# A change to a kernel

A Trainium2 kernel in Tile. Each change is traced through the code before it is run; then its result is given, and at the end why.

## The inputs

From the reference program:

~~~python
kernel_name = 'mk_gnn_preln_d1_gnn_r8_fca230'
_drawn_inputs = setup_inputs
def setup_inputs(seed: int=0):
    np.random.seed(seed)
    _w = jnp.asarray
    def _rec_inputs():
        import jax
        import jax.numpy as jnp
        _gk = jax.random.key(seed)
        x = -0.000202 + 1 * jax.random.normal(jax.random.fold_in(_gk, 1), (6250, 64), jnp.float32)
        _s = jax.random.randint(jax.random.fold_in(_gk, 2), (100000,), 0, 6250, jnp.int32)
        _d = jax.random.randint(jax.random.fold_in(_gk, 3), (100000,), 0, 6250, jnp.int32)
        _loop = jnp.arange(6250, dtype=jnp.int32)
        src = jnp.concatenate([_s, _d, _loop])
        dst = jnp.concatenate([_d, _s, _loop])
        _o = jnp.argsort(dst, stable=True)
        src = src[_o]
        dst = dst[_o]
        edge_attr_64 = -5.16925e-05 + 1.00005 * jax.random.normal(jax.random.fold_in(_gk, 11), (206250, 64), jnp.float32)
        return (x, src, dst, edge_attr_64)
    x, src, dst, edge_attr_64 = _rec_inputs()
    def _L0_gnn_setup():
        import jax, jax.numpy as jnp
        import numpy as np
        N_NODES = 12500
        N_EDGES = 200000
        D = 64
        key = jax.random.key(seed)
        ks = jax.random.split(key, 7)
        x = jax.random.normal(ks[0], (N_NODES, D), dtype=jnp.float32)
        edge_index = jax.random.randint(ks[1], (2, N_EDGES), 0, N_NODES, dtype=jnp.int64)
        edge_attr = jax.random.normal(ks[2], (N_EDGES, D), dtype=jnp.float32)
        s = 1.0 / np.sqrt(D)
        W1 = jax.random.normal(ks[3], (D, D), dtype=jnp.float32) * s
        b1 = jnp.zeros((D,), dtype=jnp.float32)
        W2 = jax.random.normal(ks[4], (D, D), dtype=jnp.float32) * s
        b2 = jnp.zeros((D,), dtype=jnp.float32)
        return {'x': x, 'edge_index': edge_index, 'edge_attr': edge_attr, 'W1': W1, 'b1': b1, 'W2': W2, 'b2': b2}
    _L0_gnn_all = _L0_gnn_setup()
    _L0_gnn_in = {k: v for k, v in _L0_gnn_all.items() if k in ('W1', 'b1', 'W2', 'b2')}
    del _L0_gnn_all
    return {'x': x, 'src': src, 'dst': dst, 'edge_attr_64': edge_attr_64, 'L0_gnn_W1': _L0_gnn_in['W1'], 'L0_gnn_b1': _L0_gnn_in['b1'], 'L0_gnn_W2': _L0_gnn_in['W2'], 'L0_gnn_b2': _L0_gnn_in['b2']}
def setup_inputs(seed=0):
    import zlib
    import numpy as np
    out = dict(_drawn_inputs(seed))
    spreads = {'L0_gnn_b1': (0.0, 0.8), 'L0_gnn_b2': (0.0, 0.8)}
    factors = {}
    for name, (base, spread) in spreads.items():
        noise = np.random.default_rng([zlib.crc32(name.encode()), seed]).standard_normal(out[name].shape)
        drawn = base * np.exp(spread * noise) if base else spread * noise
        out[name] = jnp.asarray(drawn.astype(out[name].dtype))
    for name, factor in factors.items():
        out[name] = (out[name] * factor).astype(out[name].dtype)
    return out
~~~

## The kernel

This version passes the check below. Parts that the changes do not touch are left out, as marked.

~~~python
from contextlib import ExitStack
import concourse.bass as bass
import concourse.tile as tile
from concourse import mybir
from concourse.bass import ds
from concourse.masks import make_identity
from concourse._compat import with_exitstack
F32 = mybir.dt.float32
I32 = mybir.dt.int32
I16 = mybir.dt.int16
BF16 = mybir.dt.bfloat16
F16 = mybir.dt.float16
AF = mybir.ActivationFunctionType
ALU = mybir.AluOpType
AX = mybir.AxisListType
DVE = mybir.EngineType.DVE
N, E, D = 6250, 206250, 64
P = 128
G = 6
GE = P * G
NG = E // GE
TE = E - NG * GE
TP, TG = 71, 6
assert TP * TG == TE
TJ = 3
TD = TJ * P - (TE - P)
C = NG * G
CT = TJ + 1
CP = C + G
W = 32
WB = 512
R = 4
NB = N // (P * R)
TN = N - NB * P * R
EPS = 1e-5
AB = 4
RV = 2
H = 3
PP, RR = 128, 49
NP = PP * RR
assert (PP - 1) * RR < N <= NP
LASTR = N - (PP - 1) * RR
PARTS, BB = 24, 2
S = 32
J = P // S
assert PARTS * BB == RR - 1 and PP == P and PARTS % J == 0
Q = PARTS * S // P
XH = 25
CUTS = [0, 13, 25, 37, 49]
assert CUTS[-1] == RR and XH in CUTS
RAW = 3
F0 = 5
SETS = 3
RG = 2 * SETS
HEAD, PAIR = 2 * RG - 1, 4 * RG - 3
SINGLES, DOUBLES = 3, 11
assert F0 + SINGLES * HEAD + DOUBLES * PAIR == NG + 1 and SETS == 3
GROUPS, RATES = [], []
g = F0
for h in range(SINGLES + 2 * DOUBLES):
    last = h >= SINGLES and (h - SINGLES) % 2
    GROUPS += [(g, g + 1), (g + 2,), (g + 3, g + 4)]
    g += 5
    GROUPS += [(g, g + 1), (g + 2,), (g + 3, g + 4)] if last else [(g, g + 1), (g + 2, g + 3), (g + 4, g + 5)]
    g += 5 if last else 6
    RATES += [4 if last else 5] * 2 * SETS
KS = len(GROUPS)
KD = KS // 2
WHOLE = [gs[0] for gs in GROUPS if len(gs) == 1]
NCH = KS // SETS
CC = SETS * 2 * H
BIAS, STEP, AMONG = 4096, 512, 1024
QW = Q // 2
PLACED = [0, 2, 6, 22, 38, NCH]
RING, AHEAD, EAS = 11, 9, 4
UP, FINE = 2.0 ** 12, 2.0 ** 11
HALF_LAST = 2.0 ** -24 * (1 + 2.0 ** -9)
NUDGE, ODD = 0.12 * 2.0 ** -12, 0.35 * 2.0 ** -12
CHECKS = [NG // 4, NG // 2, 3 * NG // 4, NG - 12]
READY = [min(NG, -(-E * P * R * (c + 1) // (N * GE)) + 1) for c in range(NB)]
# ... lines 81 to 95 left out
):
    nc = tc.nc
    ctx.enter_context(tc.manual_schedule())
    const = ctx.enter_context(tc.tile_pool(name="const", bufs=1))
    work = ctx.enter_context(tc.tile_pool(name="work", bufs=2))
    rank = ctx.enter_context(tc.tile_pool(name="rank", bufs=2))
    dram = ctx.enter_context(tc.tile_pool(name="dram", bufs=1, space=bass.MemoryType.DRAM))
    psum = ctx.enter_context(tc.tile_pool(name="psum", bufs=2, space=bass.MemoryType.PSUM))
    src_sb = const.tile([P, CP], I32, name="src_sb")
    dst_sb = const.tile([P, CP], I32, name="dst_sb")
    FIRST = (F0 + HEAD) * G
    nc.sync.dma_start(out=src_sb[:, :FIRST], in_=src_main[:, :FIRST])
    ln_stack = ExitStack()
    lnp = ln_stack.enter_context(tc.tile_pool(name="ln", bufs=2))
    assert (PP - 1) * RR + XH <= N
    xs = [lnp.tile([PP, n, D], F32, name=f"x{i}", bufs=1) for i, n in enumerate((XH, RR - XH))]
    def x_rows(r, n):
        i = r // XH
        return xs[i][:, r - i * XH:r - i * XH + n]
    eps_sb = const.tile([P, 1], F32, name="eps_sb")
    nc.vector.memset(eps_sb, EPS)
    def x_load(eng, p0, p1, r0, r1, n0):
        i = r0 // XH
        eng.dma_start(out=xs[i][p0:p1, r0 - i * XH:r1 - i * XH].rearrange("p r d -> p (r d)"),
                      in_=bass.AP(tensor=x.tensor, offset=x.offset + n0 * D,
                                  ap=[[RR * D, p1 - p0], [1, (r1 - r0) * D]]))
# ... lines 122 to 127 left out
    nc.sync.dma_start(out=dst_sb[:, :C], in_=dst_main)
    nc.sync.dma_start(out=src_sb[:, FIRST:C], in_=src_main[:, FIRST:])
    warm = const.tile([P, 1], F32, name="warm")
    nc.scalar.activation(warm, eps_sb, AF.Sqrt)
    def tail_load(t_sb, tail):
        flat = tail.rearrange("p j -> (p j)")
        nc.sync.dma_start(out=t_sb[:, CP - CT:CP - 1], in_=flat[:TJ * P].rearrange("(p j) -> p j", j=TJ))
        nc.sync.dma_start(out=t_sb[:, CP - 1:], in_=flat[TE - P:].rearrange("(p j) -> p j", j=1))
    nc.vector.memset(src_sb[:, C:CP - CT], 0.0)
    nc.vector.memset(dst_sb[:, C:CP - CT], 0.0)
    w1_sb = const.tile([P, D], F32, name="w1_sb")
    w2_sb = const.tile([P, D], F32, name="w2_sb")
    b1_sb = const.tile([P, 1], F32, name="b1_sb")
    b2_sb = const.tile([P, D], F32, name="b2_sb")
    ident = lnp.tile([P, P], F32, name="ident", bufs=1)
    make_identity(nc, ident)
    slots = const.tile([P, W], F32, name="slots")
    nc.gpsimd.iota(slots, pattern=[[1, W]], base=1, channel_multiplier=0,
                   allow_small_or_imprecise_dtypes=True)
    ones = const.tile([P, P], F32, name="ones")
    nc.vector.memset(ones, 1.0)
    from0 = const.tile([P, S, H], F16, name="from0")
    nc.gpsimd.iota(from0, pattern=[[1, S], [0, H]], base=AMONG, channel_multiplier=0, allow_small_or_imprecise_dtypes=True)
    ident_b = const.tile([P, P], BF16, name="ident_b")
    nc.vector.tensor_copy(ident_b, ident)
    from_b = const.tile([P, PARTS, H], F16, name="from_b")
    nc.gpsimd.iota(from_b, pattern=[[1, PARTS], [0, H]], base=BIAS // STEP, channel_multiplier=0,
                   allow_small_or_imprecise_dtypes=True)
    ident_h = const.tile([P, P], F16, name="ident_h")
    nc.vector.tensor_copy(ident_h, ident)
    ones_b = const.tile([P, P], F16, name="ones_b")
    nc.vector.memset(ones_b, 1.0)
    weigh_high = const.tile([P, P], F16, name="weigh_high")
    weigh_sign = const.tile([P, P], F16, name="weigh_sign")
    weigh_last = const.tile([P, P], F16, name="weigh_last")
    for t, by in ((weigh_high, FINE), (weigh_sign, 2 * FINE), (weigh_last, -FINE * HALF_LAST)):
        nc.vector.tensor_scalar_mul(t, ident, by)
    upper = const.tile([P, P], F16, name="upper")
    nc.gpsimd.affine_select(out=upper, in_=ones_b, compare_op=ALU.is_gt, fill=0.0, base=0,
                            pattern=[[1, P]], channel_multiplier=-1)
    nc.vector.scalar_tensor_tensor(upper, ident_h, float(AMONG), upper, op0=ALU.mult, op1=ALU.add)
    ids = const.tile([P, Q], F32, name="ids")
    for j in range(J):
        nc.gpsimd.iota(ids[j * S:(j + 1) * S], pattern=[[STEP * J, Q]], base=BIAS + STEP * j + AMONG,
                       channel_multiplier=1, allow_small_or_imprecise_dtypes=True)
    quarter = const.tile([P, 1], F32, name="quarter")
    for j in range(J):
        nc.vector.memset(quarter[j * S:(j + 1) * S], float(j))
    nodes_of = const.tile([P, BB + 1], F32, name="nodes_of")
    nc.gpsimd.iota(nodes_of, pattern=[[PP, BB + 1]], base=1, channel_multiplier=1, allow_small_or_imprecise_dtypes=True)
    hp = const.tile([PP, RR, 2, D], F16, name="hp")
    h_rows = dram.tile([NP, D], F32, name="h_rows")
    z = const.tile([P, N + W], F32, name="z")
    zero = const.tile([P, 1], F32, name="zero")
    nc.vector.memset(zero, 0.0)
    nc.vector.memset(z[:D, N:], 0.0)
    eas = [const.tile([P, 2, G, D], F32, name=f"ea{i}") for i in range(EAS)]
    xgs = [const.tile([P, 2, H, D], F32, name=f"xg{i}") for i in range(RING)]
    RAWS = (F0 + 1) // 2
    set_of = {g: (k, i) for k, gs in enumerate(GROUPS) for i, g in enumerate(gs)}
    set_of.update((g, (g // 2 - RAWS, g % 2)) for g in range(F0))
    def ring(ts, g):
        k, i = set_of[g]
        return ts[(k + RAWS) % len(ts)][:, i]
    raws = {}
    def rows_of(g):
        if g >= F0:
            return ring(xgs, g)
        if g not in raws:
            raws[g] = lnp.tile([P, G, D], F32, name="xr", bufs=F0)
        return raws[g]
    def attr_load(ea, g):
        if g < NG:
            nc.sync.dma_start(out=ea.rearrange("p j d -> p (j d)"),
                              in_=edge_attr[g * GE:(g + 1) * GE, :].rearrange("(p j) d -> p (j d)", j=G))
        else:
            nc.sync.dma_start(out=ea[:, G - CT:G - 1].rearrange("p j d -> p (j d)"),
                              in_=edge_attr[C * P:(C + TJ) * P, :].rearrange("(p j) d -> p (j d)", j=TJ))
            nc.sync.dma_start(out=ea[:, G - 1, :], in_=edge_attr[E - P:, :])
    beats, paces = [], []
    beat = mybir.DependencyInfo(mybir.DependencyClass.Sync, mybir.DependencyReason.ANTI)
    gathers = [0]
    def gather(xg, idx, n, rows, behind=()):
        for j in range(n):
            it = nc.gpsimd.indirect_dma_start(
                out=xg[:, j, :], out_offset=None, in_=rows[:, :],
                in_offset=bass.IndirectOffsetOnAxis(ap=idx[:, j:j + 1], axis=0))
            gathers[0] += 1
            if gathers[0] % 2 == 0:
                for _ in range(8):
                    nc.gpsimd.engine_nop()
            if j >= n - len(behind):
                tc.add_manual_dep(it.ins, behind[j - n + len(behind)].ins.name, beat, reason="pace")
    def first_col(g):
        return 0 if g < NG else G - CT
    def pool_cols(g):
        return G if g < F0 else 0 if g in WHOLE else G - H
    def fetch(g, behind=()):
        lo, hi = first_col(g), pool_cols(g)
        if hi:
            gather(rows_of(g)[:, lo:], src_sb[:, g * G + lo:g * G + hi], hi - lo, x if g < RAW else h_rows, behind[lo:])
    def load(g, behind=()):
        attr_load(ring(eas, g), g)
        fetch(g, behind)
    def attr_set(k):
        gs = GROUPS[k]
        if len(gs) == 2 and gs[1] < NG:
            g = gs[0]
            nc.sync.dma_start(out=eas[(k + RAWS) % EAS].rearrange("p g j d -> p g (j d)"),
                              in_=edge_attr[g * GE:(g + 2) * GE, :].rearrange("(g p j) d -> p g (j d)", g=2, j=G))
        else:
            for g in gs:
                attr_load(ring(eas, g), g)
    pending = [(g, j) for k in range(AHEAD, KS) for g in GROUPS[k] for j in range(first_col(g), pool_cols(g))]
    gates = [0, 0]
    def fetch_next(k, behind):
        rate = RATES[min(k + AHEAD, KS - 1)]
        gates[0] += rate
        if pending and gates[0] >= 5 * (gates[1] + 1):
            gates[1] += 1
            assert k < set_of[pending[0][0]][0] < k + RING
            g, j = pending.pop(0)
            gather(rows_of(g)[:, j:], src_sb[:, g * G + j:], 1, h_rows, [behind])
    for g in range(RAW):
        load(g)
    tail_load(dst_sb, dst_tail)
    tail_load(src_sb, src_tail)
    part = const.tile([P, NCH, CC], F16, name="part")
    node = const.tile([P, NCH, CC], F16, name="node")
    assert PARTS <= S
    assert 3 * CC * max(to - c for c, to in zip(PLACED, PLACED[1:])) <= 2 * WB
    def in_all(t, n):
        return t[:, :n].unsqueeze(1).to_broadcast([P, RG, n, H])
    def over(t, n):
        return t.rearrange("p (g j) -> p g j", j=H).unsqueeze(2).to_broadcast([P, RG, n, H])
    def stretches(t_sb, c0, c1):
        wide = c0 >= 2 * SINGLES
        n, size, chunks = ((c1 - c0) // 4, PAIR, 4) if wide else ((c1 - c0) // 2, HEAD, 2)
        assert n * chunks == c1 - c0 and (wide or c1 <= 2 * SINGLES)
        g0 = GROUPS[c0 * SETS][0]
        t = t_sb[:, g0 * G:(g0 + n * size) * G].rearrange("p (e g j) -> p e g j", g=size, j=G)
        parts = []
        for w in range(chunks):
            a = GROUPS[(c0 + w) * SETS][0] - g0
            if len(GROUPS[(c0 + w) * SETS + 1]) == 1:
                parts += [(t[:, :, a:a + 2, G - H:], w, slice(0, 2)),
                          (t[:, :, a + 2:a + 3].rearrange("p e o (g j) -> p e (o g) j", j=H), w, slice(2, 4)),
                          (t[:, :, a + 3:a + 5, G - H:], w, slice(4, RG))]
            else:
                parts += [(t[:, :, a:a + RG, G - H:], w, slice(0, RG))]
        return chunks, parts
    def places(c0, c1):
        n = c1 - c0
        held = [work.tile([P, WB], F32, name="ow").bitcast(I16) for _ in range(2)]
        def at(i):
            return held[i // 3][:, i % 3 * n * CC:][:, :n * CC].rearrange("p (c s) -> p c s", s=CC)
        own, off, row, second, third = at(0), at(1), at(3), at(4), at(5).bitcast(F16)
        chunks, parts = stretches(src_sb, c0, c1)
        for src, w, gs in parts:
            nc.vector.tensor_copy(own.rearrange("p c s -> p (c s)")
                                  .rearrange("p (e w g j) -> p e w g j", w=chunks, g=RG, j=H)[:, :, w, gs], src)
            yield
        nc.vector.tensor_scalar(row, own, 1.0 / RR, 0.5 / RR + 0.5, op0=ALU.mult, op1=ALU.add)
        yield
        nc.vector.scalar_tensor_tensor(off, row, float(-RR), own, op0=ALU.mult, op1=ALU.add)
        yield
        it = nc.vector.tensor_scalar(second, off, 1.0 / PARTS, (RR + 0.5) / PARTS - 0.5, op0=ALU.mult, op1=ALU.add)
        if c0 == 2:
            paces.append(it)
        yield
        nc.vector.scalar_tensor_tensor(node[:, c0:c1], second, float(PP), row, op0=ALU.mult, op1=ALU.add)
        yield
        nc.vector.tensor_scalar(third, second, float(BB), quarter[:, 0:1], op0=ALU.is_equal, op1=ALU.mult)
        yield
        nc.vector.scalar_tensor_tensor(off, second, float(-PARTS), off, op0=ALU.mult, op1=ALU.add)
        yield
        it = nc.vector.scalar_tensor_tensor(part[:, c0:c1], off, float(RR + BIAS // STEP), third, op0=ALU.add, op1=ALU.add)
        if c0 == 2:
            paces.append(it)
    spot_rows = dram.tile([NCH * CC, P], BF16, name="spot_rows")
    made = {}
    ats, marks, holds, ranks, spot_i = {}, {}, {}, {}, {}
    def rank_at(c):
        ats[c] = rank.tile([P, RG, PARTS, H], F16, name="at")
        nc.vector.tensor_tensor(ats[c], over(part[:, c], PARTS), in_all(from_b, PARTS), ALU.is_equal)
    def rank_count(c):
        ps = psum.tile([P, RG, PARTS, H], F32, name="rows", bufs=1)
        at = ats[c]
        nc.tensor.matmul(ps, upper, at, start=True, stop=False)
        for d in range(1, H):
            last = nc.tensor.matmul(ps[:, :, :, d:], ones_b, at[:, :, :, :H - d], start=False, stop=(d == H - 1))
        if c < 3:
            beats.append(last)
        made[c] = ps
    def rank_of(c):
        ranks[c] = rank.tile([P, CC], F16, name="rank_of")
        with nc.allow_low_precision("a rank and AMONG make a whole number below 2048"):
            nc.vector.tensor_reduce(ranks[c].rearrange("p (g j) -> p g j", j=H),
                                    made.pop(c).rearrange("p g m j -> p g j m"), AX.X, ALU.max)
        yield
        spot_i[c] = rank.tile([P, CC], I16, name="spot_i")
        it = nc.vector.scalar_tensor_tensor(spot_i[c], part[:, c], float(STEP), ranks[c], op0=ALU.mult, op1=ALU.add)
        if c == 0:
            paces.append(it)
    mark_rows = [const.tile([P, RG, S, H], F16, name=f"marks{i}") for i in range(2)]
    for t in mark_rows:
        nc.vector.memset(t, 0.0)
    def rank_marks(c):
        marks[c] = mark_rows[c % 2]
        nc.vector.tensor_tensor(marks[c][:, :, :PARTS], ats.pop(c), over(node[:, c], PARTS), ALU.mult)
    def rank_holds(c):
        holds[c] = rank.tile([P, RG, S, H], F16, name="holds", bufs=1)
        it = nc.vector.tensor_tensor(holds[c], over(ranks[c], S), in_all(from0, S), ALU.is_equal)
        if c == 0:
            paces.append(it)
    def rank_fits(c):
        rk = ranks.pop(c).rearrange("p (g j) -> p g j", j=H)
        pieces = ((0, 2, G - H), (2, 4, 0), (4, RG, G - H)) if len(GROUPS[c * SETS + 1]) == 1 else ((0, RG, G - H),)
        for u, to, c0 in pieces:
            g = GROUPS[c * SETS + u // 2][0]
            if c0:
                mine = slot[:, g * G:(g + to - u) * G].rearrange("p (g j) -> p g j", j=G)[:, :, c0:]
            else:
                mine = slot[:, g * G:(g + 1) * G].rearrange("p (g j) -> p g j", j=H)
            nc.vector.scalar_tensor_tensor(mine, rk[:, u:to], float(AMONG + S), mine, op0=ALU.is_lt, op1=ALU.mult)
            yield
    def rank_turn(c):
        turned = psum.tile([CC, P], BF16, name="rows", bufs=1)
        nc.tensor.transpose(turned, spot_i.pop(c).bitcast(BF16), ident_b)
        made[c] = turned
    def rank_turned(c):
        turned = made.pop(c)
        sp = rank.tile([CC, P], BF16, name="sp")
        nc.scalar.copy(sp, turned)
        nc.sync.dma_start(out=spot_rows[c * CC:(c + 1) * CC, :], in_=sp)
    lines = {}
    def source(c):
        n = RG // 2
        ps = psum.tile([n * S, 2, n * S], F32, name="rows", bufs=1)
        mk, oh = marks.pop(c), holds.pop(c)
        for u in range(2):
            for t in range(H):
                row = lambda a: a[:, u * n:(u + 1) * n, :, t].rearrange("p g s -> p (g s)")
                last = nc.tensor.matmul(ps[:, u], row(mk), row(oh), start=(t == 0), stop=(t == H - 1))
        if c < 2:
            beats.append(last)
        made[c] = ps
    def sourced(c):
        ps, n = made.pop(c), RG // 2
        col = rank.tile([PARTS, RG * S], I16, name="source")
        for i in range(n):
# ... lines 379 to 381 left out
        if not odd:
            lines[e] = dram.tile([SETS, PARTS, 4 * S], I16, name="source_row", bufs=3)
        u = odd * RG
        for to in (4, 6) if not odd else (8, 12):
            d, v, n = u // 4, u % 4 * S, (to - u) * S
            nc.sync.dma_start(out=lines[e][d, :, v:v + n], in_=col[:, (u - odd * RG) * S:][:, :n])
            u = to
    half_banks = [psum.tile([P, 512], F32, name=f"half{i}", bufs=1) for i in range(3)]
    pick_banks = [[psum.tile([P, 512], F32, name=f"pick{i}{j}", bufs=1) for j in range(2)] for i in range(2)]
# ... lines 391 to 393 left out
    def next_turn():
        turns_made[0] += 1
        return turns[turns_made[0] % 4]
    def ln_head(r, n):
        xv = x_rows(r, n)
        s = lnp.tile([PP, n], F32, name="ln_s")
        nc.vector.tensor_reduce(s, xv, AX.X, ALU.add)
        nc.vector.tensor_scalar_mul(s, s, 1.0 / D)
        nc.vector.tensor_tensor(xv, xv, s.unsqueeze(2).to_broadcast([PP, n, D]), ALU.subtract)
        sq = lnp.tile([PP, n, D], F32, name="ln_sq")
        nc.scalar.activation(sq, xv, AF.Square)
        return r, n, sq
    def ln_var(r, n, sq):
        v = lnp.tile([PP, n], F32, name="ln_v")
        nc.vector.tensor_reduce(v, sq, AX.X, ALU.add)
        nc.scalar.activation(v, v, AF.Sqrt, bias=eps_sb[:PP], scale=1.0 / D)
        return r, n, v
    def ln_rows(r, n, v):
        h = x_rows(r, n)
        nc.vector.reciprocal(v, v)
        nc.vector.tensor_scalar_mul(v, v, UP)
        nc.vector.scalar_tensor_tensor(h, h, 0.0, v.unsqueeze(2).to_broadcast([PP, n, D]),
                                       op0=ALU.max, op1=ALU.mult)
        nc.sync.dma_start(
            out=h_rows.rearrange("(p r) d -> p r d", r=RR)[:, r:r + n].rearrange("p r d -> p (r d)"),
            in_=h.rearrange("p r d -> p (r d)"),
        )
        return r, n, h
    turned_rows = []
    def ln_turn(r, m, h):
        for i in range(0, m, 4):
            n = min(4, m - i)
            pt = next_turn()[:D].rearrange("d (u p) -> d u p", u=4)
            for u in range(n):
                nc.tensor.transpose(pt[:, u, :], h[:, i + u, :], ident[:PP, :PP])
            turned_rows.append((pt, r + i, n))
    def ln_turned():
        zv = z[:D, :NP].rearrange("d (p r) -> d p r", r=RR)
        for pt, r, n in turned_rows:
            nc.scalar.activation(zv[:, :, r:r + n], pt[:, :n].rearrange("d u p -> d p u"), AF.Copy, scale=1.0 / UP)
        turned_rows.clear()
    def ln_parts(r, m, h):
        hi, lo = hp[:, r:r + m, 0], hp[:, r:r + m, 1]
        rest = lnp.tile([PP, m, D], F32, name="rest")
        sign = lnp.tile([PP, m, D], F16, name="sign")
        nc.scalar.copy(hi, h)
        nc.scalar.mul(rest, h, FINE)
        yield
        nc.vector.scalar_tensor_tensor(rest, hi, -FINE, rest, op0=ALU.mult, op1=ALU.add)
        nc.vector.scalar_tensor_tensor(lo, hi, NUDGE, rest, op0=ALU.mult, op1=ALU.add)
        yield
        nc.vector.tensor_tensor(rest, lo, rest, ALU.subtract)
        nc.vector.scalar_tensor_tensor(sign, hi, ODD, rest, op0=ALU.mult, op1=ALU.is_lt)
        yield
        nc.scalar.activation(sign, sign, AF.Copy, bias=1.0, scale=-2.0)
        yield
        nc.vector.tensor_tensor(hi, hi, sign, ALU.mult)
    def add_attr(y, xg, ea):
        nc.vector.scalar_tensor_tensor(y, xg, 1.0 / UP, ea, op0=ALU.mult, op1=ALU.add)
    def combine(xg, ea, n):
        add_attr(xg[:, :n], xg[:, :n], ea[:, :n])
        nc.scalar.activation(ea[:, :n], xg[:, :n], AF.Relu)
        return ea
    left = const.tile([P, CP], I16, name="left")
    flag = const.tile([1, 1], I32, name="flag")
    most = const.tile([P, len(CHECKS)], F32, name="most")
    def find_left(i):
# ... lines 461 to 465 left out
        nc.vector.scalar_tensor_tensor(lf, sl, float(W), lf, op0=ALU.is_gt, op1=ALU.add)
# ... lines 467 to 475 left out
        done = const.tile([1, NG + 1], F32, name="done")
        for c in range(-1, NB):
            to = READY[c + 1] + 1 if c + 1 < NB else NG + 1
            fr = READY[c] + 1 if c >= 0 else 0
            if fr < to:
                nc.vector.memset(done[:, fr:to], float(P * R * (c + 1)))
        nc.vector.tensor_tensor(done, base, done, ALU.is_lt)
        yield
        late = const.tile([1, 1], F32, name="late")
        nc.vector.tensor_reduce(late, done, AX.X, ALU.max)
        nc.vector.tensor_reduce(most[:, :1], most, AX.X, ALU.max)
        pf = psum.tile([P, R * D], F32, name="rows", bufs=1)
# ... lines 488 to 490 left out
    def starts_for(g):
        if 0 <= g <= NG and g not in starts:
            g -= g % RV
            n = min(RV, NG + 1 - g)
            _, vals = nc.values_load_multi_w_load_instructions(
                dst_sb[0:1, g * G:(g + n - 1) * G + 1:G], engines=(DVE,), min_val=0, max_val=N - 1,
                skip_runtime_bounds_check_because="dst holds numbers of nodes")
            for k, v in enumerate(vals):
                starts[g + k] = v
    backs, sources, spots, found, picked, halves = {}, {}, {}, {}, {}, [0]
    def source_load(d):
        sources[d] = rank.tile([P, PARTS * 4 * S], I16, name="sources", bufs=2)
        nc.sync.dma_start(out=sources[d], in_=lines[d // SETS][d % SETS].rearrange("(o m) s -> o (m s)", o=1)
                          .to_broadcast([P, PARTS * 4 * S]))
    def spot_load(d):
        spots[d] = rank.tile([P, 4 * H * P], BF16, name="spots", bufs=1)
        nc.sync.dma_start(out=spots[d], in_=spot_rows[d * 4 * H:(d + 1) * 4 * H, :]
                          .rearrange("(o t) s -> o (t s)", o=1).to_broadcast([P, 4 * H * P]))
    def find(d):
        found[d] = hot.tile([P, PARTS * BB + J, 4, S], F16, name="found")
        nc.vector.tensor_scalar(found[d][:, BB * PARTS:].rearrange("p m u s -> p (m u s)"),
                                sources[d][:, :J * 4 * S], nodes_of[:, BB:], None, op0=ALU.is_equal)
        yield
        for b in range(BB):
            for m in (0, PARTS // 2):
                nc.vector.tensor_scalar(
                    found[d][:, b * PARTS + m:b * PARTS + m + PARTS // 2].rearrange("p m u s -> p (m u s)"),
                    sources[d][:, m * 4 * S:(m + PARTS // 2) * 4 * S], nodes_of[:, b:b + 1], None, op0=ALU.is_equal)
                yield
        sources.pop(d)
    def back(d):
        backs[d] = hot.tile([P, QW, 2, 4 * H, P], F16, name="backs")
        for q in range(QW):
            for w in range(2):
                nc.vector.tensor_scalar(backs[d][:, q, w].rearrange("p t s -> p (t s)"), spots[d].bitcast(I16),
                                        ids[:, w * QW + q:w * QW + q + 1], None, op0=ALU.is_equal)
                yield
        spots.pop(d)
    across, turned = {}, {}
    def next_half():
        halves[0] += 1
        return half_banks[halves[0] % 3]
    def across_of(d, q):
# ... lines 534 to 537 left out
        for j in range(J):
            m = q * J + j
            for b in range(BB):
                last = nc.tensor.matmul(ps[:, j * P:(j + 1) * P], hp[:, b * PARTS + m].rearrange("p t d -> p (t d)"),
                                        found[d][:, b * PARTS + m].rearrange("p u s -> p (u s)"),
                                        start=(b == 0 and q > 0), stop=(b == BB - 1 and (q > 0 or j == J - 1)))
        beats.append(last)
        across[d, q] = hot.tile([P, 4, J, S], F16, name="across", bufs=3)
        nc.scalar.copy(across[d, q].rearrange("p u j s -> p j u s"), ps.rearrange("p (j u s) -> p j u s", j=J, u=4))
    def turn_of(d, q):
        ps, ac = next_half(), across.pop((d, q))
        for u in range(4):
            last = nc.tensor.matmul(ps[:, u * P:(u + 1) * P], ac[:, u].rearrange("p j s -> p (j s)"), ident_h,
                                    start=True, stop=True)
        turned[d, q] = ps
        return last
    def turn_out(d, q):
        if q == 0:
            picked[d] = hot.tile([P, Q, 4, 2 * D], F16, name="picked")
        nc.scalar.copy(picked[d][:, q].rearrange("p u d -> p (u d)"), turned.pop((d, q)))
    def pick(k, i, t):
        d, u = k // 2, k % 2 * 2 + i
        ps = pick_banks[k % 2][i][:, :2 * H * D].rearrange("p (w t d) -> p w t d", w=2, t=H)
        for q in range(Q):
            it = nc.tensor.matmul(ps[:, :, t], backs[d][:, q % QW, q // QW, u * H + t, :],
                                  picked[d][:, q, u].rearrange("p (w d) -> p w d", w=2), start=(q == 0), stop=(q == Q - 1))
            if (u * H + t) % 2 == q // QW and q % QW == QW - 1 and (u * H + t) % (2 * H) < 2 * H - 1:
                fetch_next(k, it)
    def norm_edges(xg):
        s = work.tile([P, G], F32, name="raw_s")
        nc.vector.tensor_reduce(s, xg, AX.X, ALU.add)
        nc.vector.tensor_scalar_mul(s, s, 1.0 / D)
        it = nc.vector.tensor_tensor(xg, xg, s.unsqueeze(2).to_broadcast([P, G, D]), ALU.subtract)
        paces.append(it)
        sq = lnp.tile([P, G, D], F32, name="raw_sq")
        nc.scalar.activation(sq, xg, AF.Square)
        fill()
        v = work.tile([P, G], F32, name="raw_v")
        paces.append(nc.vector.tensor_reduce(v, sq, AX.X, ALU.add))
        nc.scalar.activation(v, v, AF.Sqrt, bias=eps_sb, scale=1.0 / D)
        fill()
        nc.vector.reciprocal(v, v)
        it = nc.vector.scalar_tensor_tensor(xg, xg, 0.0, v.unsqueeze(2).to_broadcast([P, G, D]),
                                       op0=ALU.max, op1=ALU.mult)
        paces.append(it)
    aggs, hots, msgs = {}, {}, {}
    def sum_into_z(g):
        at = starts[g]
        nc.vector.tensor_tensor(z[:, ds(at, W)], z[:, ds(at, W)], aggs.pop(g), ALU.add)
    def one_hot(gs):
        n = len(gs) * G
        g = gs[0]
        if g < F0 - 1:
            oh = lnp.tile([P, G, W], F32, name="oh_raw", bufs=F0)
        else:
            oh = work.tile([P, 2 * G, W], F32, name="oh", bufs=2)
        mine = slots if g < F0 else slots_in[set_of[g][0] % 2]
        it = nc.vector.tensor_tensor(
            oh[:, :n], slot[:, g * G:g * G + n].unsqueeze(2).to_broadcast([P, n, W]),
            mine.unsqueeze(1).to_broadcast([P, n, W]), ALU.is_equal)
        if g < F0:
            paces.append(it)
        for i, g in enumerate(gs):
            hots[g] = oh[:, i * G:(i + 1) * G]
    def first_messages(g):
        ea, xg = ring(eas, g), rows_of(g)
        if g < RAW:
            norm_edges(xg)
            nc.vector.tensor_tensor(ea, ea, xg, ALU.add)
        else:
            add_attr(ea, xg, ea)
        nc.scalar.activation(ea, ea, AF.Relu)
        msgs[g] = ea
    fetched = {}
    def picks_of(k, i):
        return pick_banks[k % 2][i][:, :2 * H * D].rearrange("p (w s) -> p w s", w=2)
    def decode_parts(k, i):
        if i == 0:
            fetched[k] = (work.tile([P, 2, 2, H * D], F16, name="both", bufs=1),
                          work.tile([P, 2, H * D], F16, name="minus", bufs=1))
        both, minus = fetched[k]
        nc.scalar.copy(both[:, i], picks_of(k, i))
        nc.scalar.activation(minus[:, i], both[:, i, 0], AF.Relu, scale=-1.0)
    def decode_sum(k, i):
        both, minus = fetched[k]
        terms = (weigh_high, both[:, i, 0]), (ident_h, both[:, i, 1]), (weigh_sign, minus[:, i]), (weigh_last, minus[:, i])
        for j, (weights, rows) in enumerate(terms):
            nc.tensor.matmul(picks_of(k, i)[:, 0], weights, rows, start=(j == 0), stop=(j == len(terms) - 1))
    def decode(k):
        n = len(GROUPS[k])
        ea, xg = eas[(k + RAWS) % EAS][:, :n], xgs[(k + RAWS) % RING]
        to = ea[:, :, G - H:] if n == 2 else ea[:, 0].rearrange("p (i j) d -> p i j d", i=2)
        for i in range(2):
            one = to[:, i].rearrange("p j d -> p (j d)")
            nc.vector.scalar_tensor_tensor(one, picks_of(k, i)[:, 0], 1.0 / (UP * FINE), one, op0=ALU.mult, op1=ALU.add)
            yield
        if n == 2:
            nc.vector.scalar_tensor_tensor(ea[:, :, :G - H].rearrange("p g j d -> p g (j d)"), xg.rearrange("p g j d -> p g (j d)"),
                                           1.0 / UP, ea[:, :, :G - H].rearrange("p g j d -> p g (j d)"), op0=ALU.mult, op1=ALU.add)
            yield
    def messages(k):
        gs = GROUPS[k]
        msg = eas[(k + RAWS) % EAS][:, :len(gs)]
        nc.scalar.activation(msg, msg, AF.Relu)
        for i, g in enumerate(gs):
            msgs[g] = msg[:, i]
    def window_of(g):
        k, i = set_of[g]
        if k < -1:
            return pick_banks[1][i][:, 3 * P + (k + RAWS) * W:][:, :W]
        return pick_banks[k % 2][i][:, 3 * P:][:, :W]
    def window_sum(g):
        lo, oh, msg, pa = first_col(g), hots.pop(g), msgs.pop(g), window_of(g)
        for j in range(lo, G):
            i = (j - lo) % 2
            last = nc.tensor.matmul(pa[i * D:(i + 1) * D], msg[:, j, :], oh[:, j, :], start=(j < lo + 2), stop=(j >= G - 2))
        aggs[g] = pa
        return last
    xbs = {}
    def old_rows(c):
        n0 = c * P * R
        p, r = (P, R) if c < NB else (TN, 1)
        xb = work.tile([P, R, D], F32, name="xb")
        nc.sync.dma_start(out=xb[:p, :r].rearrange("p r d -> p (r d)"),
                          in_=x[n0:n0 + p * r, :].rearrange("(p r) d -> p (r d)", r=r))
        return xb
    def parts_of(c):
        if c < NB:
            return (slice(0, D), 0, P // 2, R), (slice(D, P), P // 2, P // 2, R)
        return ((slice(0, D), 0, TN, 1),)
    def hidden(c):
        p1 = psum.tile([P, P // 2 * R], F32, name="rows", bufs=1)
        xb = xbs.pop(c) if c in xbs else old_rows(c)
        h1 = work.tile([P, R, P // 2], F32, name="h1").rearrange("f r p -> f (r p)")
        for at, p0, p, r in parts_of(c):
            n0 = c * P * R + p0 * r
            nc.tensor.matmul(p1[at, :p * r], w1_sb, z[:, n0:n0 + p * r], start=True, stop=True)
        rows = slice(0, at.stop)
        nc.scalar.activation(h1[rows, :p * r].rearrange("d (r p) -> d r p", r=r),
                             p1[rows, :p * r].rearrange("d (p r) -> d r p", r=r), AF.Relu, bias=b1_sb[rows])
        return h1, xb
    def result(c, h1, xb, bank=None):
        p2 = psum.tile([P, R * D], F32, name="rows", bufs=1) if bank is None else bank[:, :R * D]
        for at, p0, p, r in parts_of(c):
            for k in range(r):
                nc.tensor.matmul(p2[p0:p0 + p, k * D:(k + 1) * D], h1[at, k * p:(k + 1) * p], w2_sb[at],
                                 start=True, stop=True)
        p = p0 + p
        o = work.tile([P, R, D], F32, name="o")
        nc.scalar.copy(o[:p, :r].rearrange("p r d -> p (r d)"), p2[:p, :r * D])
        return o, xb
    def base_rows(c, xb):
        p, r = (P, R) if c < NB else (TN, 1)
        nc.vector.tensor_tensor(xb[:p, :r], xb[:p, :r], b2_sb[:p].unsqueeze(1).to_broadcast([p, r, D]), ALU.add)
    def store(c, o, xb, queue=nc.sync):
        n0 = c * P * R
        p, r = (P, R) if c < NB else (TN, 1)
        nc.vector.tensor_tensor(o[:p, :r], o[:p, :r], xb[:p, :r], ALU.add)
        queue.dma_start(out=out[n0:n0 + p * r, :].rearrange("(p r) d -> p (r d)", r=r),
                        in_=o[:p, :r].rearrange("p r d -> p (r d)"))
    hid, res = {}, {}
    def blocks_behind(gs):
        for c in sorted(hid):
            res[c] = result(c, *hid.pop(c))
        for c in range(NB):
            if READY[c] in gs:
                hid[c] = hidden(c)
    def blocks_out():
        for c in sorted(res):
            if c not in ready:
                ready.add(c)
            else:
                base_rows(c, res[c][1])
                store(c, *res.pop(c))
    ready = set()
    def groups_of(k):
        if k >= 0:
            return GROUPS[k]
        return [g for g in range(F0) if set_of[g][0] == k]
    def chunk(i, then):
        if i % (2 * SETS) == 0 and 0 <= i // (2 * SETS) < NCH:
            then(i // (2 * SETS))
    def is_set(k):
        return 0 <= k < KS
    searches = []
    def sums(k):
        for g in groups_of(k):
            last = window_sum(g)
        beats.append(last)
    def adds(k):
        for g in groups_of(k):
            sum_into_z(g)
            yield
    def weave(*steps):
        steps = [step for step in steps if step is not None]
        while steps:
            steps = [step for step in steps if next(step, True) is None]
    def counting(k, *steps):
        for step in steps:
            c, r = divmod(k + COUNTED[step], SETS)
            if r == 0 and 0 <= c < NCH:
                weave(step(c))
    def counted_by_columns(k):
        for step in (rank_of, rank_at, rank_marks, rank_holds, rank_fits):
            c, r = divmod(k + COUNTED[step], SETS)
            if r == 0 and 0 <= c < NCH:
                yield from step(c) or (None,)
    COUNTED = {rank_at: 13, rank_count: 11, rank_of: 10, rank_turn: 9,
               rank_turned: 9, rank_marks: 9, rank_holds: 9, rank_fits: 9, source: 8, sourced: 8}
    def searching(u):
        for c, to in zip(PLACED[2:], PLACED[3:]):
            if u == max(0, 2 * RG * (c // 2) - 60):
                searches.append(places(c, to))
        for _ in range(2 if u < 2 * RG else 1):
            if searches and next(searches[0], True):
                searches.pop(0)
    def across_at(a):
        if a < KD * Q:
            across_of(*divmod(a, Q))
    def turn_at(a):
        if a < KD * Q:
            turn_of(*divmod(a, Q))
            turn_out(*divmod(a, Q))
    def banked_steps(k):
        if k:
            yield from decode(k - 1)
            one_hot(GROUPS[k - 1])
            yield
        if k > 1:
            yield from adds(k - 3)
    def other_steps(k):
        for g in groups_of(k - 2):
            starts_for(g)
        searching(2 * k)
        yield
        blocks_out()
        yield
        searching(2 * k + 1)
    def compares(k):
        d, odd = divmod(k, 2)
        if not odd and d + 2 < KD:
            yield from find(d + 2)
        if odd and d + 1 < KD:
            yield from back(d + 1)
# ... lines 782 to 785 left out
        for _ in range(3):
# ... lines 787 to 828 left out
    def fill():
        while split:
            if next(split[0], True) is None:
                return
            split.pop(0)
    slot = const.tile([P, CP], I16, name="slot")
    base = const.tile([1, NG + 1], F32, name="base")
    def bases():
        nc.vector.tensor_copy(dst_sb[0:1, C:C + 1], dst_sb[0:1, CP - CT:CP - CT + 1])
        nc.vector.tensor_copy(base, dst_sb[0:1, 0:C + 1:G])
        pb = psum.tile([P, P * R], F32, name="rows", bufs=1)
        nc.tensor.matmul(pb[:, :NG + 1], ones[0:1, :], base, start=True, stop=True)
        return pb
    def slots_of_edges(pb):
        it = nc.vector.scalar_tensor_tensor(
            slot[:, :C].rearrange("p (g j) -> p g j", j=G),
            dst_sb[:, :C].rearrange("p (g j) -> p g j", j=G), 1.0,
            pb[:, :NG].unsqueeze(2).to_broadcast([P, NG, G]), op0=ALU.add, op1=ALU.subtract)
        paces.append(it)
        nc.vector.scalar_tensor_tensor(
            slot[:, CP - CT:], dst_sb[:, CP - CT:], 1.0,
            pb[:, NG:NG + 1].to_broadcast([P, CT]), op0=ALU.add, op1=ALU.subtract)
        nc.vector.memset(slot[:TD, CP - 1:], 0.0)
        nc.vector.memset(slot[:, C:CP - CT], 1.0)
    for _ in places(0, 2):
        pass
    rank_at(0)
    quarters = list(zip(CUTS, CUTS[1:]))
    heads = [ln_head(r, to - r) for r, to in quarters[:2]]
    rows = []
    for r, to in quarters[2:]:
        v = ln_var(*heads.pop(0))
        heads.append(ln_head(r, to - r))
        rows.append(ln_rows(*v))
    for v in [ln_var(*heads.pop(0)) for _ in range(2)]:
# ... lines 864 to 876 left out
    nc.sync.dma_start(out=w1_sb[D:], in_=w1)
    for half_of in (slice(0, D), slice(D, P)):
        nc.sync.dma_start(out=w2_sb[half_of], in_=w2)
        nc.sync.dma_start(out=b1_sb[half_of], in_=b1.rearrange("(d o) -> d o", o=1))
    nc.sync.dma_start(out=b2_sb, in_=b2.rearrange("(o d) -> o d", o=1).to_broadcast([P, D]))
    for _ in places(2, PLACED[2]):
        pass
    slots_of_edges(pb)
    weave(rank_fits(0))
    load(RAW, paces[:1])
    source_load(0)
    spot_load(0)
    for g in range(F0):
# ... lines 890 to 910 left out
        ln_turned()
        if g < len(rows):
            ln_turn(*rows[g])
        if g >= 1:
            beats.append(window_sum(g - 1))
        if g == 0:
            load(4, paces[1:5])
        if g == 1:
            load(5, paces[5:8])
            load(6, paces[8:11])
        if g == 2:
            load(7)
            fetch(8, paces[11:14])
        if g == 3:
            fetch(9, paces[14:17])
            fetch(10, beats[-3:])
        if g == 4:
            for later in range(11, 21):
                fetch(later, beats[-3:])
    while split:
        fill()
    for step in (rank_of, rank_marks, rank_holds, rank_fits, rank_turn, rank_turned, source, sourced):
        weave(step(2))
    rank_at(3)
    rank_count(3)
    weave(rank_of(3))
    rank_at(4)
    ln_stack.close()
    hot = ctx.enter_context(tc.tile_pool(name="hot", bufs=2))
# ... lines 940 to 951 left out
    source_load(2)
    for to in slots_in:
        nc.vector.tensor_copy(to, slots)
    weave(adds(-3))
    weave(adds(-2))
    for k in range(KS):
        both_units(k)
    assert not searches and not pending
    any_left = nc.values_load(flag[0:1, 0:1], min_val=0, max_val=P * N)
    xbs[NB] = old_rows(NB)
    decode_sum(KS - 1, 0)
    decode_parts(KS - 1, 1)
    decode_sum(KS - 1, 1)
    decoded, summed = decode(KS - 1), adds(KS - 3)
    messages(KS - 2)
    one_hot(GROUPS[KS - 1])
    weave(decoded, summed)
    messages(KS - 1)
    for k in (KS - 2, KS - 1):
        for g in groups_of(k):
            starts_for(g)
    sums(KS - 2)
    weave(adds(KS - 2))
    sums(KS - 1)
    for g in range(KS - 4, KS - 1):
        behind.extend(groups_of(g))
    blocks_behind(behind)
    for c in sorted(res):
        base_rows(c, res[c][1])
        store(c, *res.pop(c))
    weave(adds(KS - 1))
    ends = dict(hid)
    for c in range(NB):
        if READY[c] in groups_of(KS - 1):
            ends[c] = hidden(c)
    ends[NB] = hidden(NB)
# ... lines 988 to 991 left out
    for c in sorted(res):
        store(c, *res[c], nc.scalar if c == NB else nc.sync)
    def all_windows(msg, lf, n):
        for w in range(0, N, WB):
            wn = min(WB, N - w)
            lw = work.tile([P, G], F32, name="lw")
            nc.vector.tensor_scalar(lw[:, :n], lf, float(w), None, op0=ALU.subtract)
            pw = psum.tile([D, WB], F32, name="rows", bufs=1)
            for j in range(n):
                ow = work.tile([P, WB], F32, name="ow")
                nc.vector.tensor_scalar(ow[:, :wn], wide[:, :wn], lw[:, j:j + 1], None, op0=ALU.is_equal)
                nc.tensor.matmul(pw[:, :wn], msg[:, j, :], ow[:, :wn], start=(j == 0), stop=(j == n - 1))
            nc.vector.tensor_tensor(z[:D, w:w + wn], z[:D, w:w + wn], pw[:, :wn], ALU.add)
    wide = hot.tile([P, PARTS * BB + J, 4, S], F16, name="found").rearrange("p m u s -> p (m u s)").bitcast(F32)[:, :WB]
    with tc.If(any_left > 0):
        nc.gpsimd.iota(wide, pattern=[[1, WB]], base=1, channel_multiplier=0, allow_small_or_imprecise_dtypes=True)
        with tc.For_i(0, NG, 1) as i:
            idx = work.tile([P, G], I32, name="idx")
            lf = work.tile([P, G], F32, name="lf")
            nc.vector.tensor_copy(idx, src_sb[:, ds(i * G, G)])
            nc.vector.tensor_copy(lf, left[:, ds(i * G, G)])
            ea = eas[0][:, 0]
# ... lines 1014 to 1018 left out
        ea = eas[0][:, 0]
        attr_load(ea, NG)
        xa = xgs[0].rearrange("p g j d -> p (g j) d")
        gather(xa[:, G - CT:], src_sb[:, CP - CT:], CT, h_rows)
        all_windows(combine(xa[:, G - CT:], ea[:, G - CT:], CT), left[:, CP - CT:], CT)
        for c in range(NB + 1):
# ... lines 1025 to 1027 left out
_OUTS = [((N, D), 'float32')]
def kernel(x, src, dst, edge_attr_64, L0_gnn_W1, L0_gnn_b1, L0_gnn_W2, L0_gnn_b2):
# ... lines 1030 to 1034 left out
    def groups(a):
        a = _np.asarray(a)
        main = a[:NG * GE].reshape(NG, P, G).transpose(1, 0, 2).reshape(P, NG * G)
        return main, a[NG * GE:].reshape(TP, TG)
# ... lines 1039 to 1046 left out
    for name, a in ins.items():
        a = _np.ascontiguousarray(a)
        arrays[f"in_{name}_dram"] = a
        args.append(nc.dram_tensor(f"in_{name}_dram", a.shape, _mybir.dt.from_np(a.dtype), kind="ExternalInput").ap())
    for i, (shape, dtype) in enumerate(_OUTS):
        dt = _mybir.dt.from_np(_np.dtype(dtype))
        args.append(nc.dram_tensor(f"out_{i}_dram", shape, dt, kind="ExternalOutput").ap())
# ... lines 1054 to 1059 left out
~~~

## The check

Each version is built for the chip and then run in the instruction-level simulator with its race detector on. The run must end, and the outputs must be finite and agree with the reference within bounds. A version can fail by a data race, a semaphore race, a deadlock, NaN or inf, wrong values, a read of memory that it has not written, or a refusal by the build. The simulator fills memory that was never written with NaN and refuses most reads of bytes that still belong to an earlier tile. Tile gives a tile its slot at its first write; tiles of one tag take their slots in the order in which the code first writes them, while other ready work may be reordered; a deadlock over slots is found when the kernel is built.

## Change 1, to the kernel above

~~~diff
--- before.py
+++ after.py
@@ -52,18 +52,8 @@
 F0 = 5
 SETS = 3
 RG = 2 * SETS
-HEAD, PAIR = 2 * RG - 1, 4 * RG - 3
-SINGLES, DOUBLES = 3, 11
-assert F0 + SINGLES * HEAD + DOUBLES * PAIR == NG + 1 and SETS == 3
-GROUPS, RATES = [], []
-g = F0
-for h in range(SINGLES + 2 * DOUBLES):
-    last = h >= SINGLES and (h - SINGLES) % 2
-    GROUPS += [(g, g + 1), (g + 2,), (g + 3, g + 4)]
-    g += 5
-    GROUPS += [(g, g + 1), (g + 2,), (g + 3, g + 4)] if last else [(g, g + 1), (g + 2, g + 3), (g + 4, g + 5)]
-    g += 5 if last else 6
-    RATES += [4 if last else 5] * 2 * SETS
+assert (NG + 1 - F0) % RG == 0 and SETS == 3
+GROUPS = [(g, g + 1) for g in range(F0, NG + 1, 2)]
 KS = len(GROUPS)
 KD = KS // 2
 WHOLE = [gs[0] for gs in GROUPS if len(gs) == 1]
@@ -103,7 +93,7 @@
     psum = ctx.enter_context(tc.tile_pool(name="psum", bufs=2, space=bass.MemoryType.PSUM))
     src_sb = const.tile([P, CP], I32, name="src_sb")
     dst_sb = const.tile([P, CP], I32, name="dst_sb")
-    FIRST = (F0 + HEAD) * G
+    FIRST = (F0 + 2 * RG) * G
     nc.sync.dma_start(out=src_sb[:, :FIRST], in_=src_main[:, :FIRST])
     ln_stack = ExitStack()
     lnp = ln_stack.enter_context(tc.tile_pool(name="ln", bufs=2))
@@ -206,22 +196,17 @@
             nc.sync.dma_start(out=ea[:, G - 1, :], in_=edge_attr[E - P:, :])
     beats, paces = [], []
     beat = mybir.DependencyInfo(mybir.DependencyClass.Sync, mybir.DependencyReason.ANTI)
-    gathers = [0]
     def gather(xg, idx, n, rows, behind=()):
         for j in range(n):
             it = nc.gpsimd.indirect_dma_start(
                 out=xg[:, j, :], out_offset=None, in_=rows[:, :],
                 in_offset=bass.IndirectOffsetOnAxis(ap=idx[:, j:j + 1], axis=0))
-            gathers[0] += 1
-            if gathers[0] % 2 == 0:
-                for _ in range(8):
-                    nc.gpsimd.engine_nop()
             if j >= n - len(behind):
                 tc.add_manual_dep(it.ins, behind[j - n + len(behind)].ins.name, beat, reason="pace")
     def first_col(g):
         return 0 if g < NG else G - CT
     def pool_cols(g):
-        return G if g < F0 else 0 if g in WHOLE else G - H
+        return G if g < F0 else G - H
     def fetch(g, behind=()):
         lo, hi = first_col(g), pool_cols(g)
         if hi:
@@ -239,12 +224,8 @@
             for g in gs:
                 attr_load(ring(eas, g), g)
     pending = [(g, j) for k in range(AHEAD, KS) for g in GROUPS[k] for j in range(first_col(g), pool_cols(g))]
-    gates = [0, 0]
     def fetch_next(k, behind):
-        rate = RATES[min(k + AHEAD, KS - 1)]
-        gates[0] += rate
-        if pending and gates[0] >= 5 * (gates[1] + 1):
-            gates[1] += 1
+        if pending:
             assert k < set_of[pending[0][0]][0] < k + RING
             g, j = pending.pop(0)
             gather(rows_of(g)[:, j:], src_sb[:, g * G + j:], 1, h_rows, [behind])
@@ -260,33 +241,16 @@
         return t[:, :n].unsqueeze(1).to_broadcast([P, RG, n, H])
     def over(t, n):
         return t.rearrange("p (g j) -> p g j", j=H).unsqueeze(2).to_broadcast([P, RG, n, H])
-    def stretches(t_sb, c0, c1):
-        wide = c0 >= 2 * SINGLES
-        n, size, chunks = ((c1 - c0) // 4, PAIR, 4) if wide else ((c1 - c0) // 2, HEAD, 2)
-        assert n * chunks == c1 - c0 and (wide or c1 <= 2 * SINGLES)
-        g0 = GROUPS[c0 * SETS][0]
-        t = t_sb[:, g0 * G:(g0 + n * size) * G].rearrange("p (e g j) -> p e g j", g=size, j=G)
-        parts = []
-        for w in range(chunks):
-            a = GROUPS[(c0 + w) * SETS][0] - g0
-            if len(GROUPS[(c0 + w) * SETS + 1]) == 1:
-                parts += [(t[:, :, a:a + 2, G - H:], w, slice(0, 2)),
-                          (t[:, :, a + 2:a + 3].rearrange("p e o (g j) -> p e (o g) j", j=H), w, slice(2, 4)),
-                          (t[:, :, a + 3:a + 5, G - H:], w, slice(4, RG))]
-            else:
-                parts += [(t[:, :, a:a + RG, G - H:], w, slice(0, RG))]
-        return chunks, parts
     def places(c0, c1):
         n = c1 - c0
         held = [work.tile([P, WB], F32, name="ow").bitcast(I16) for _ in range(2)]
         def at(i):
             return held[i // 3][:, i % 3 * n * CC:][:, :n * CC].rearrange("p (c s) -> p c s", s=CC)
         own, off, row, second, third = at(0), at(1), at(3), at(4), at(5).bitcast(F16)
-        chunks, parts = stretches(src_sb, c0, c1)
-        for src, w, gs in parts:
-            nc.vector.tensor_copy(own.rearrange("p c s -> p (c s)")
-                                  .rearrange("p (e w g j) -> p e w g j", w=chunks, g=RG, j=H)[:, :, w, gs], src)
-            yield
+        g0 = F0 + c0 * RG
+        nc.vector.tensor_copy(own.rearrange("p c (g j) -> p (c g) j", j=H),
+                              src_sb[:, g0 * G:(g0 + n * RG) * G].rearrange("p (g j) -> p g j", j=G)[:, :, G - H:])
+        yield
         nc.vector.tensor_scalar(row, own, 1.0 / RR, 0.5 / RR + 0.5, op0=ALU.mult, op1=ALU.add)
         yield
         nc.vector.scalar_tensor_tensor(off, row, float(-RR), own, op0=ALU.mult, op1=ALU.add)
@@ -342,15 +306,10 @@
             paces.append(it)
     def rank_fits(c):
         rk = ranks.pop(c).rearrange("p (g j) -> p g j", j=H)
-        pieces = ((0, 2, G - H), (2, 4, 0), (4, RG, G - H)) if len(GROUPS[c * SETS + 1]) == 1 else ((0, RG, G - H),)
-        for u, to, c0 in pieces:
-            g = GROUPS[c * SETS + u // 2][0]
-            if c0:
-                mine = slot[:, g * G:(g + to - u) * G].rearrange("p (g j) -> p g j", j=G)[:, :, c0:]
-            else:
-                mine = slot[:, g * G:(g + 1) * G].rearrange("p (g j) -> p g j", j=H)
-            nc.vector.scalar_tensor_tensor(mine, rk[:, u:to], float(AMONG + S), mine, op0=ALU.is_lt, op1=ALU.mult)
-            yield
+        g0 = F0 + c * RG
+        mine = slot[:, g0 * G:(g0 + RG) * G].rearrange("p (g j) -> p g j", j=G)[:, :, G - H:]
+        nc.vector.scalar_tensor_tensor(mine, rk, float(AMONG + S), mine, op0=ALU.is_lt, op1=ALU.mult)
+        yield
     def rank_turn(c):
         turned = psum.tile([CC, P], BF16, name="rows", bufs=1)
         nc.tensor.transpose(turned, spot_i.pop(c).bitcast(BF16), ident_b)
@@ -561,7 +520,7 @@
         for q in range(Q):
             it = nc.tensor.matmul(ps[:, :, t], backs[d][:, q % QW, q // QW, u * H + t, :],
                                   picked[d][:, q, u].rearrange("p (w d) -> p w d", w=2), start=(q == 0), stop=(q == Q - 1))
-            if (u * H + t) % 2 == q // QW and q % QW == QW - 1 and (u * H + t) % (2 * H) < 2 * H - 1:
+            if (u * H + t) % 2 == q // QW and q % QW == QW - 1:
                 fetch_next(k, it)
     def norm_edges(xg):
         s = work.tile([P, G], F32, name="raw_s")
@@ -919,13 +878,13 @@
             load(5, paces[5:8])
             load(6, paces[8:11])
         if g == 2:
-            load(7)
-            fetch(8, paces[11:14])
+            load(7, paces[11:14])
+            load(8, paces[14:17])
         if g == 3:
-            fetch(9, paces[14:17])
+            fetch(9, beats[-3:])
             fetch(10, beats[-3:])
         if g == 4:
-            for later in range(11, 21):
+            for later in range(11, GROUPS[AHEAD][0]):
                 fetch(later, beats[-3:])
     while split:
         fill()
~~~

### Trace

1. Hunks in order.
- Constants: `HEAD`, `PAIR`, `SINGLES`, `DOUBLES`, `RATES` go; `GROUPS = [(g, g + 1) for g in range(F0, NG + 1, 2)]`. This alters `KS`, `KD`, `NCH`, `WHOLE`, `PLACED`.
- `FIRST`: split of the `src_sb` load.
- `gather`: the counter and 8 `engine_nop` per two gathers go.
- `pool_cols`: no `WHOLE` case.
- `fetch_next`: one gather per call; `xgs` ring slots.
- `stretches` goes; `places` copies `src_sb` to `own` ("ow" tag) in one instruction.
- `rank_fits`: one write of `slot` per chunk.
- `pick`: the last clause of the fetch condition goes.
- Opening: `load(8)` joins `load(7)`, `fetch` to `GROUPS[AHEAD][0]`; `eas` and `xgs` slots.

2. Constants. NG = 206250 // 768 = 268, TE = 426, C = 1608, CP = 1614. NG + 1 - F0 = 264, a multiple of RG = 6, so the new assert holds. GROUPS is (5,6), (7,8), ..., (267,268): KS = 132, KD = 66, NCH = 44. The old loop gave 25 × 6 = 150 sets, which covered the same 264 groups. KS is even and divisible by 3, and NCH is even, so pairs d and chunk pairs close: `spot_rows` has 44 × 18 = 792 rows and `spot_load` reads up to 66 × 12 = 792. `lines[d // SETS]` needs up to index 21, and chunks 42 and 43 make it. PLACED = [0, 2, 6, 22, 38, 44]; the widest span 16 gives 3 × 18 × 16 = 864 ≤ 1024.

3. `FIRST` = (5 + 12) × 6 = 102. `places(0, 2)` reads groups 5 to 16, columns 30 to 101. Both DMAs, `[:, :FIRST]` and `[:, FIRST:C]`, precede it in the code and together still cover 0 to 1607. Bytes are all written under `src_sb`.

4. `places`. `g0 = F0 + c0 * RG`; the source view is [128, n·6, 3] and `own.rearrange("p c (g j) -> p (c g) j", j=H)` is [128, n·6, 3]: equal shapes, and c with g merges because s is contiguous within a chunk of 18. Order: chunk c, u = 0..5, column 3 + j, which is what `over` and `(u * H + t)` expect with two groups per set. Middle trip c0 = 22: g0 = 137, to group 233. Last trip c0 = 38: g0 = 233, 36 groups, end 269 × 6 = 1614 = CP. Tail columns 1608 and 1609 come from the memset and 1610 to 1613 from `tail_load`. The copy casts I32 to I16 in SBUF on the vector engine, as the removed copies did with the same dtypes; node numbers below 6250 are exact in fp32, the Trainium skill's VectorE page putting the exact range below 2^24.

5. Timing of `places` in the loop: is `part` written before `rank_at` reads it? A generator now takes 8 `next` calls. `places(6, 22)` starts at u = 0 with two steps per u, done at u = 3; `rank_at(6)` runs at k = 5. `places(22, 38)` starts at u = 72 and ends at u = 79; `rank_at(22)` is k = 53, u = 106. `places(38, 44)` starts at u = 168 and ends at 175; `rank_at(38)` is k = 101. No two of them overlap, so the two "ow" slots suffice, and `searches` is empty at the closing assert.

6. `rank_fits`. `mine` is [128, 6, 3] from columns `(5 + 6c) * 6` on, and `rk` is [128, 6, 3]. Last c = 43: groups 263 to 268, end column 1614. In-place with the same elements in the same order: `mine` is both in1 and out exactly, so no shifted overlap. `slot[:, C:CP - CT]` and the tail columns are written in `slots_of_edges`, before `rank_fits(0)`. The trailing `yield` keeps it a generator, as `weave` needs. Its stage is k = 3c - 9; for c = 43 that is k = 120, while group 263 is first used in set 129. The dispatch of `find_left` is not printed; `CHECKS[-1]` = 256 lies in set 125, later than 120.

7. Gather pacing, the main suspicion: do gathers overrun the ring of 11? Q = 6, QW = 3. For each (k, i, t), `(u * H + t) % 2 == q // QW and q % QW == QW - 1` holds for exactly one q (2 or 5). So a set k makes 2 × 3 = 6 calls. `pending` holds sets 9 to 131 with 2 × 3 gathers each, except set 131 with 3 + 1. Thus pick of k pops exactly set k + 9: k = 0 pops set 9 and 0 < 9 < 11; k = 60 pops 69; k = 122 pops set 131's four, then the list is empty. Total 122 × 6 + 4 = 736, against 792 calls. `not pending` holds.

8. Does set k + 9 overwrite rows not yet decoded? Its slot is (k + 12) % 11 = (k + 1) % 11, last held by set k - 2. `decode(k - 2)` comes in `banked_steps(k - 1)`. `both_units` is partly left out, but the epilogue begins with `decode_sum(KS - 1, 0)` right after the loop, so pick of KS - 1 lies inside it, which fits pick of k in unit k. The old assert already allowed sets up to k + 10; k + 9 is inside it. Tile orders the write after the read that the code puts first.

9. Opening. `GROUPS[9][0]` = 23, so groups 11 to 22 are fetched; 5 to 10 come from `load(5)`, `load(6)`, `load(7)`, `load(8)`, `fetch(9)`, `fetch(10)`. Sets 0 to 8 are complete, with no gap or repeat against `pending`, which begins at set 9. Their slots are 3 to 10 and 0; raw groups use `lnp` tiles, so no clash.

10. `load(8)` is a new early write: set 1, slot (1 + 3) % 4 = 0, half 1, which held group 1's messages. At g == 2 the line `beats.append(window_sum(g - 1))` for group 1 comes before the load, and `hots`/`msgs` of group 1 are popped there. The last reader precedes the writer in the code and Tile adds the wait. `attr_set` from set 2 on takes slot 1, the same set index as before; set 1 is now wholly loaded by the two loads.

11. Manual dependencies. `paces[14:17]` and `beats[-3:]` are slices of instructions already issued, so every edge points backward; a short slice only paces less, since `j >= n - len(behind)`. With n = 3 and three entries the index runs 0 to 2. No cycle arises under manual order. The nops carried no wait or increment, so no ordering leaves with them. Descriptor space on the Pool queue is not tallied here; the Trainium skill's hang page names overflow by complex patterns, and each gather is still one column of 128 rows, paced by one `pick` matmul each in the loop.

12. Tail set 131. `first_col(268)` = 2, so one gather goes to `xg[:, 2:]`. `decode` reads all three columns; columns 0 and 1 of slot 134 % 11 = 2 were written for set 120, so they are finite. `eas` slot 2 likewise holds old data there. `window_sum` starts at lo = 2, so neither counts. Columns 3 to 5 come through picks.

13. Register starts: `starts_for` aligns g to even and loads two; pairs of either parity occurred before, since the 11-group and 21-group strides shifted parity. One-element leftovers are bounded. No printed line still uses `HEAD`, `PAIR`, `RATES` or `stretches`; `WHOLE` stays defined.

14. Forecast: every count closes on the new grouping, columns 0 to 2 by gather and 3 to 5 by picks for all of groups 5 to 268. The riskiest new access is the gather into `xgs` at six per set, closed by pick of k always popping set k + 9, whose slot's former owner was decoded one unit before. The remaining doubt lies in unprinted lines. A pass is expected.

Verdict before the run: it passes the check (chance of passing: 89 in 100).

### Result

The version passed the check. It also gave the right result on a Trainium2 chip.

## Why change 1 passed

A near version read memory that it had not written, or went out of bounds:

~~~text
RuntimeError: Attempt to read data for sbuf tensor xg0_146 (id: 38) accessed memory that's uninitialized
~~~

From that version to this one:

~~~diff
--- before.py
+++ after.py
@@ -197,5 +197,4 @@
     beats, paces = [], []
     beat = mybir.DependencyInfo(mybir.DependencyClass.Sync, mybir.DependencyReason.ANTI)
-    gathers = [0]
     def gather(xg, idx, n, rows, behind=()):
         for j in range(n):
@@ -203,8 +202,4 @@
                 out=xg[:, j, :], out_offset=None, in_=rows[:, :],
                 in_offset=bass.IndirectOffsetOnAxis(ap=idx[:, j:j + 1], axis=0))
-            gathers[0] += 1
-            if gathers[0] % 2 == 0:
-                for _ in range(8):
-                    nc.gpsimd.engine_nop()
             if j >= n - len(behind):
                 tc.add_manual_dep(it.ins, behind[j - n + len(behind)].ins.name, beat, reason="pace")
@@ -884,11 +879,11 @@
             load(6, paces[8:11])
         if g == 2:
-            load(7)
-            fetch(8, paces[11:14])
+            load(7, paces[11:14])
+            load(8, paces[14:17])
         if g == 3:
-            fetch(9, paces[14:17])
+            fetch(9, beats[-3:])
             fetch(10, beats[-3:])
         if g == 4:
-            for later in range(11, 21):
+            for later in range(11, GROUPS[AHEAD][0]):
                 fetch(later, beats[-3:])
     while split:
~~~

The riskiest place is the join between the opening gathers and `fetch_next`. `pending` starts at set `AHEAD` = 9, so everything before that set must be fetched in the opening. With `GROUPS = [(g, g + 1) for g in range(F0, NG + 1, 2)]`, set 9 is (23, 24), and `range(11, GROUPS[AHEAD][0])` covers groups 11 to 22, leaving no gap.

The near version kept `range(11, 21)` with the pairs. Groups 21 and 22, which are set 8, then got no gather from either side. Their ring slot is (8 + 3) % 11 = 0, which is the tensor named in "xg0_146 ... accessed memory that's uninitialized". Slot 0 has no earlier owner, so `decode(8)` is the likely reader; the message does not name the instruction. The rule comes from the message and the code: each slot must be gathered before `decode` reads it.

In the kernel before the change 21 was right. Its single-group sets made sets 6 to 8 equal to (16, 17), (18,), (19, 20), so set 9 began at 21.

The same hunk turns `fetch(8)` into `load(8)`. Group 8 is now the second half of set 1, and by the printed lines only `load(8)` brings its `edge_attr`. With `fetch(8)` alone, stale group 1 messages would likely remain there.

The trace in hindsight. The forecast was right. Step 9 decided it: `GROUPS[9][0]` = 23, groups 11 to 22 fetched, "no gap or repeat against `pending`". Step 7 closed the other side with 736 gathers, and step 10 the early write of `load(8)`.

Step 4 is false in "to group 233": 96 groups from 137 end at 232. Step 14 is false in "columns 0 to 2 by gather and 3 to 5 by picks for all of groups 5 to 268": group 268 gathers only column 2, as step 12 has it. Step 6 is false in "keeps it a generator, as `weave` needs": `weave` drops steps that are None, and `rank_marks` and `rank_holds`, which have no `yield`, go through it in the same loop.

Steps 8 and 10 rested on left-out lines for the order inside `both_units` and the calls of `attr_set`. The chip run settles the untallied descriptor load of step 11 for this version.

To carry over. When a regrouping moves where a steady-state prefetch list begins, recompute the opening's literal bound from the new grouping and check that each group before that start is fetched once, with its attributes as well as its rows.
